# A change to a kernel

A Trainium2 kernel in raw Bass. Each change is traced through the code before it is run; then its result is given, and at the end why.

## The inputs

From the reference program:

~~~python
kernel_name = 'mk_conv_seq_d1_conv_nchw64_c0af1e'
_drawn_inputs = setup_inputs
def setup_inputs(seed: int = 0):
    np.random.seed(seed)
    _w = jnp.asarray
    def _rec_inputs():
        import jax
        import jax.numpy as jnp
        _gk = jax.random.key(seed)
        x = -0.000125 + 0.9999 * jax.random.normal(jax.random.fold_in(_gk, 1), (2, 64, 512, 512), jnp.float32)
        return x
    x = _rec_inputs()
    def _L0_conv_setup():
        import jax, jax.numpy as jnp
        import numpy as np
        from jax import lax
        _REC_LO = np.array([0.23037781330885523, 0.7148465705525415, 0.6308807679295904, -0.02798376941698385, -0.18703481171888114, 0.030841381835986965, 0.032883011666982945, -0.010597401784997278], dtype=np.float32)
        _DEC_LO = _REC_LO[::-1].copy()
        _DEC_HI = (_REC_LO * np.array([-1.0, 1.0] * 4, dtype=np.float32)).copy()
        _FLEN = 8
        _K = 0.1
        _LN_EPS = 1e-05
        def _dwt_last(x):
            pad = [(0, 0)] * (x.ndim - 1) + [(_FLEN - 1, _FLEN - 1)]
            xe = jnp.pad(x, pad, mode='symmetric')[..., 1:]
            L = xe.shape[-1]
            lhs = xe.reshape(-1, 1, L)
            rhs = jnp.stack([jnp.asarray(_DEC_LO[::-1]), jnp.asarray(_DEC_HI[::-1])])[:, None, :]
            y = lax.conv_general_dilated(lhs, rhs, window_strides=(2,), padding='VALID')
            y = y.reshape(x.shape[:-1] + (2, y.shape[-1]))
            return (y[..., 0, :], y[..., 1, :])
        def _dwt_axis(x, axis):
            x = jnp.swapaxes(x, axis, -1)
            a, d = _dwt_last(x)
            return (jnp.swapaxes(a, axis, -1), jnp.swapaxes(d, axis, -1))
        key = jax.random.key(seed)
        k1, k2, k3 = jax.random.split(key, 3)
        B, C, H, W = (2, 64, 512, 512)
        x = jax.random.normal(k1, (B, C, H, W), dtype=jnp.float32)
        conv_w = jax.random.normal(k2, (C, C), dtype=jnp.float32) * (1.0 / np.sqrt(C))
        conv_b = jax.random.normal(k3, (C,), dtype=jnp.float32) * 0.01
        ln_w = jnp.ones((C,), dtype=jnp.float32)
        ln_b = jnp.zeros((C,), dtype=jnp.float32)
        return {'x': x, 'conv_w': conv_w, 'conv_b': conv_b, 'ln_w': ln_w, 'ln_b': ln_b}
    _L0_conv_all = _L0_conv_setup()
    _L0_conv_in = {k: v for k, v in _L0_conv_all.items() if k in ('conv_w', 'conv_b', 'ln_w', 'ln_b', )}
    del _L0_conv_all
    return {
        "x": x,
        "L0_conv_conv_w": _L0_conv_in["conv_w"],
        "L0_conv_conv_b": _L0_conv_in["conv_b"],
        "L0_conv_ln_w": _L0_conv_in["ln_w"],
        "L0_conv_ln_b": _L0_conv_in["ln_b"],
    }
def setup_inputs(seed=0):
    import zlib
    import numpy as np
    out = dict(_drawn_inputs(seed))
    spreads = {'L0_conv_ln_w': (1.0, 0.2), 'L0_conv_ln_b': (0.0, 0.1)}
    factors = {'L0_conv_conv_b': 5.937}
    for name, (base, spread) in spreads.items():
        noise = np.random.default_rng([zlib.crc32(name.encode()), seed]).standard_normal(out[name].shape)
        drawn = base * np.exp(spread * noise) if base else spread * noise
        out[name] = jnp.asarray(drawn.astype(out[name].dtype))
    for name, factor in factors.items():
        out[name] = (out[name] * factor).astype(out[name].dtype)
    return out
~~~

## The kernel

This version passes the check below. Parts that the changes do not touch are left out, as marked.

~~~python
from contextlib import ExitStack
import concourse.bass as bass
from concourse import mybir
import numpy as np
F32 = mybir.dt.float32
F32R = mybir.dt.float32r
ALU = mybir.AluOpType
ACT = mybir.ActivationFunctionType
AX = mybir.AxisListType
B, C, H, W = 2, 64, 512, 512
P = 128
NIMG = B * C
TAPS = 8
L = (H + TAPS - 1) // 2
NB = H // P
BW = P // 2 + 3
HB = 64
QW = HB // 2 + 3
HALF = P + 3
MAIN = 2 * P
TAIL = L - MAIN
TIMG = 16
TROWS = 6
TP = TROWS * TIMG
TGROUP = 64
NTAIL = NIMG // TGROUP
LAGS = 10
K_GATE = 0.1
LN_EPS = 1e-5
GATE_ONE = 1.0 + 1e-8 / K_GATE ** 2
MB = 64
MPAD = L + 2
SEG = [(0, 103), (103, 103), (206, 102), (308, 102), (410, 102)]
SEGLOW = [0, 51, 103, 155, L - MB]
NSEG = len(SEG)
PAIRS = L + 1
RG = 4
TPS = B * RG
GPS = TPS // 2
STEPS = PAIRS // RG
TRIPS = STEPS // 2
WCOLS = 4 * RG // 2
CHUNKS = 2
CW = W // CHUNKS
QUAD = P // 4
LOW = QUAD // 2
YSQ = 8
XB = 4
PB = 2
M_LAG = 7
Z_LAG = 5
LAG = TPS + 6
# ... lines 53 to 71 left out
    last = np.zeros((P, TP), np.float32)
    last[0:TP] = tail.reshape(TP, TP)
    return np.concatenate((bands.reshape(P, -1), sums.reshape(P, -1), last), axis=1)
def lerp(n):
    s = (n + 0.5) * L / H - 0.5
    i = int(np.floor(s))
    f = s - i
    return i, (0.0 if i < 0 else 1.0 if i + 1 >= L else 1.0 - f), (1.0 if i < 0 else 0.0 if i + 1 >= L else f)
def column_upsampler():
    up = np.zeros((2, MB, W), np.float32)
    for (w0, n), low in zip(SEG, SEGLOW):
        for w in range(w0, w0 + n):
            i, a, b = lerp(w)
            for k, v in ((i, a), (i + 1, b)):
                if v:
                    up[:, k - low, w] = v
    return up.reshape(2 * MB, W)
def first_row(pair):
    return (8097 * pair - 2000) // 4096
def row_weights():
    f = np.zeros((2, C, PAIRS // 2, 2, 2), np.float32)
    seen = np.zeros(H, int)
    for pair in range(PAIRS):
        for g in range(2):
            h = tile_row(pair) + g
            i, a, b = lerp(h)
            if i + 1 == pair:
                seen[h] += 1
                f[pair % 2, :, pair // 2, :, g] = -a, -b
    assert (seen == 1).all()
    return f.reshape(P, 2 * PAIRS)
def tile_row(pair):
    return 0 if pair == 0 else H - 2 if pair == PAIRS - 1 else first_row(pair)
def selectors():
    p = np.arange(P)
    mean = np.zeros((P, TPS // 2, QUAD), np.float32)
    spread = np.zeros((P, TPS, P), np.float32)
    for t in range(TPS):
        for at in (0, LOW):
            mean[p, t // 2, at + 2 * (t // 2) + p // C] = 1.0 / C
            for chunk in range(CHUNKS):
                spread[QUAD * (2 * chunk + t % 2) + at + 2 * (t // 2) + p // C, t, p] = 1.0
    minus_low = -(p % QUAD >= LOW).astype(np.float32)[:, None]
    return mean, spread, minus_low
def build(nc, x, conv_wt, conv_b, ln_w, ln_b, c_bands, c_up, c_rows, c_mean, c_spread, c_low, out):
    m_dram = nc.dram_tensor("m_scratch", (NIMG, MPAD, L), F32, kind="Internal").ap()
    nb, ns = NB * 2 * BW, NB * 4 * BW
    x_tail = x.rearrange("b (k j i) h w -> i (b k j) h w", i=TIMG, j=TGROUP // TIMG)
    x_img = x.rearrange("b c (q p) w -> (b c) p q w", p=P)
    x_rows_of = x.rearrange("b c h w -> b h c w")
    out_rows_of = out.rearrange("b c h w -> b h c w")
    with ExitStack() as ctx:
        def sb(name, shape, dt=F32):
            return ctx.enter_context(nc.sbuf_tensor(name, shape, dt))
        def sem(name):
            return ctx.enter_context(nc.semaphore(name))
        bands = sb("bands", [P, NB, 2, BW])
        sums = sb("sums", [P, NB, 2, 2, BW])
        tail_band = sb("tail_band", [TP, TP])
        up_w = sb("up_w", [P, W])
        rows_f = sb("rows_f", [P, 2 * PAIRS])
        mean_sel = sb("mean_sel", [P, TPS // 2, QUAD])
        spread_sel = sb("spread_sel", [P, TPS, P], F32R)
        minus_low = sb("minus_low", [P, 1])
        gate_one = sb("gate_one", [P, 1])
        ln_eps = sb("ln_eps", [P, 1])
        zero_row = sb("zero_row", [P, L])
        w_t = sb("w_t", [P, C])
        w_sum = sb("w_sum", [P, 1])
        w_cent = sb("w_cent", [P, C])
        b_rows = sb("b_rows", [P, C])
        b_sum = sb("b_sum", [P, 1])
        b_col = sb("b_col", [P, 1])
        b_cent = sb("b_cent", [P, 1])
        b_scaled = sb("b_scaled", [P, 1])
        lnw_col = sb("lnw_col", [P, 1])
        lnb_col = sb("lnb_col", [P, 1])
        rec = sb("rec", [P, 2, 4, HALF])
        resid = sb("resid", [P, 4, HALF])
        scaled = sb("scaled", [P, 2, 2, HALF])
        x_rows = sb("x_rows", [P, 2, B, RG // 2, 2, W])
        m_out = sb("m_out", [P, 2, 2, L])
        m_rows = sb("m_rows", [P, B, 3, L])
        row_w = sb("row_w", [P, 2, GPS // B, 2, 2])
        q_sb = sb("q_sb", [P, 2, len(SEG), P])
        y_sq = sb("y_sq", [P, YSQ, W])
        y = sb("y", [P, 2, TPS, W])
        z = sb("z", [P, 2, TPS, W])
        def part(tensor, rows, at, shape):
            dims = [chr(ord("a") + i) for i in range(len(tensor.shape) - 1)]
            flat = tensor[:].rearrange(f"p {' '.join(dims)} -> p ({' '.join(dims)})")
            n = int(np.prod(shape))
            to = [chr(ord("a") + i) for i in range(len(shape))]
            ap = flat[0:rows, at:at + n].rearrange(f"p ({' '.join(to)}) -> p {' '.join(to)}",
                                                   **dict(zip(to[:-1], shape[:-1])))
            return ap, at + n
        x_in, _ = part(y, P, 0, (PB, NB, W))
        hfilt, _ = part(x_rows, P, 2 * TPS * W - 2 * NB * 2 * MAIN, (2, NB, 2, MAIN))
        spread_in, _ = part(x_rows, P, 0, (TPS, P))
        sd, at = part(z, P, 0, (XB, 2, 2, 2, HALF))
        energy, at = part(z, P, at, (4, HALF))
        logd, at = part(z, P, at, (4, HALF))
        sq, at = part(z, P, at, (2, 2, 2, HALF))
        x_last, _ = part(y, TP, PB * NB * W, (NIMG // TIMG, W))
        var = sb("var", [P, CW])
        lvar = sb("lvar", [P, CW])
# ... lines 178 to 183 left out
        banks = ctx.enter_context(nc.psum_tensor("banks", [P, 8, 512], F32))
# ... lines 185 to 194 left out
        tail_stored = sem("tail_stored")
        first_done = sem("first_done")
        upper_done = [sem(f"upper_done{j}") for j in range(4)]
        unit_open = sem("unit_open")
        h_done = sem("h_done")
        h_copied = [sem(f"h_copied{q}") for q in range(NB)]
        w_done = sem("w_done")
        sd_done = [sem(f"sd_done{k}") for k in range(2)]
        folded = sem("folded")
        sq_done = sem("sq_done")
        energy_done = sem("energy_done")
        log_done = sem("log_done")
        rec_done = sem("rec_done")
        resid_done = sem("resid_done")
        scaled_done = sem("scaled_done")
        m_done = sem("m_done")
        xr_landed = [[sem(f"xr_landed{b}{i}") for i in range(RG // 2)] for b in range(B)]
        mr_landed = [sem(f"mr_landed{b}") for b in range(B)]
        z_stored = [[[sem(f"z_stored{g}{b}{i}") for i in range(2)] for b in range(B)] for g in range(2)]
        wr_done = sem("wr_done")
        mixed = sem("mixed")
        low_scaled = sem("low_scaled")
        q_made = sem("q_made")
        y_done = sem("y_done")
        ysq_done = sem("ysq_done")
        y_copied = sem("y_copied")
        v_done = sem("v_done")
        var_done = sem("var_done")
        lvar_done = sem("lvar_done")
        rtry_done = sem("rtry_done")
        vr_done = sem("vr_done")
        vrr_done = sem("vrr_done")
        rstd_done = sem("rstd_done")
        rhi_done = sem("rhi_done")
        r_done = sem("r_done")
        half_spread = sem("half_spread")
        bc_done = [sem(f"bc_done{t}") for t in range(2)]
        norm_done = sem("norm_done")
        relu_done = [sem(f"relu_done{b}") for b in range(B)]
        NCONST = 10
        WREADY = 1
        block = ctx.enter_context(nc.Block())
        def h_bank(q):
            return banks[:, q, :].rearrange("p (f n) -> p f n", f=2)
        def w_bank(v):
            return banks[:, 4 + v, 0:2 * HALF].rearrange("p (s n) -> p s n", s=2)
        def w_banks(blk):
            return banks[:, 4 + 2 * blk:6 + 2 * blk, 0:2 * HALF].rearrange("p h (s n) -> p h s n", s=2)
        def y_bank(t):
            return banks[:, t % 4, :]
        def mixed_low(k):
            return banks[:, k % 4, 0:NSEG * C].rearrange("p (s c) -> p s c", s=NSEG)
        mixed_high = banks[:, 5, 0:NSEG * C].rearrange("p (s c) -> p s c", s=NSEG)
        def q_row(k, g):
            return q_sb[:, k // 2 % 2, :, g * C:(g + 1) * C]
        v_bank = banks[:, 4, 0:CW]
        def z_tile(k):
            return z[:, k // TPS % 2, k % TPS, :]
        def bc_bank(t):
            return banks[:, 6 + t % 2, :]
        @block.sync
        def _(sp):
            def load_image(i, u, h):
                cols = slice(W // 2 * h, W // 2 * h + W // 2)
                sp.dma_start(x_in[:, u, :, cols], x_img[i, :, :, cols]).then_inc(x_landed[u][h], 16)
            sp.dma_start(bands[:].rearrange("p q f n -> p (q f n)"), c_bands[:, 0:nb]).then_inc(bands_in, 16)
            for i in range(PB):
                for h in range(2):
                    load_image(i, i, h)
            sp.dma_start(sums[:].rearrange("p q f s n -> p (q f s n)"), c_bands[:, nb:nb + ns]).then_inc(sums_in, 16)
            def load_constants():
                tables = ((up_w[:], c_up), (rows_f[:], c_rows), (mean_sel[:], c_mean), (spread_in, c_spread),
                          (minus_low[:], c_low), (w_t[:], bass.AP(conv_wt.tensor, 0, [[0, 2], [C, C], [1, C]])),
                          (b_col[:], bass.AP(conv_b.tensor, 0, [[0, 2], [1, C], [1, 1]])),
                          (lnw_col[:], bass.AP(ln_w.tensor, 0, [[0, 2], [1, C], [1, 1]])),
                          (lnb_col[:], bass.AP(ln_b.tensor, 0, [[0, 2], [1, C], [1, 1]])),
                          (b_rows[:], bass.AP(conv_b.tensor, 0, [[0, P], [1, C]])))
                for dst, src in tables:
                    sp.dma_start(dst, src).then_inc(const_in, 16)
            def clear_pads():
                sp.wait_ge(cleared, 1)
                sp.dma_start(m_dram[:, 0, :], zero_row[:]).then_inc(pads_out, 16)
                sp.dma_start(m_dram[:, MPAD - 1, :], zero_row[:]).then_inc(pads_out, 16)
            def load_tail(g):
                sp.dma_start(x_last[:, bass.ds(g, 1), :], x_tail[:, bass.ds(g, 1), H - TROWS:, :].rearrange(
                    "i g r w -> r i (g w)")).then_inc(tail_in, 16)
            def store_m(i, u):
                sp.wait_ge(m_done, 2 * i + 2)
                sp.dma_start(m_dram[i, 1:1 + MAIN, :].rearrange("(k p) n -> p k n", p=P),
                             m_out[:, u]).then_inc(m_stored[u], 16)
            def image(p, k, store=True):
                i = XB * p + k
                sp.wait_ge(h_done, NB * (i - PB) + NB // 2)
                load_image(i, k % PB, 0)
                if store:
                    store_m(i - M_LAG, (k - M_LAG) % 2)
                sp.wait_ge(h_done, NB * (i - PB) + NB)
                load_image(i, k % PB, 1)
            load_constants()
            clear_pads()
            for i in range(PB, 4 * XB):
                image(0, i, store=i >= M_LAG)
                if i == 2 * XB + 1:
                    sp.wait_ge(ready, WREADY)
                    sp.dma_start(tail_band[:], c_bands[0:TP, nb + ns:]).then_inc(tail_in, 16)
            with sp.Fori(4, 4 + NIMG // TIMG) as p:
                for k in range(XB):
# ... lines 302 to 306 left out
            def load_x(step, t):
                b, r = t // RG, t % RG
                pair = RG * step + r
                low = tile_row(pair) if isinstance(step, int) else first_row(pair)
                if not (isinstance(step, int) and step == 0):
                    sp.wait_ge(y_done, TPS * step - TPS + t + 1)
                sp.dma_start(x_rows[r % 2 * C:(r % 2 + 1) * C, 0, b, r // 2],
                             x[b, :, bass.ds(low, 2), :]).then_inc(xr_landed[b][r // 2], 16)
            def load_m(step, b):
                if not (isinstance(step, int) and step == 0):
                    sp.wait_ge(mixed, GPS * step - GPS + GPS // B * (b + 1))
                of_batch = m_dram[b * C:(b + 1) * C]
                for odd in range(2):
                    n = 2 if odd else 3
                    src = of_batch[:, bass.ds(RG * step + odd, n, step=2), :]
                    sp.dma_start(m_rows[odd * C:(odd + 1) * C, b, 0:n], src).then_inc(mr_landed[b], 16)
            sp.wait_ge(pads_out, 32)
            for u in range(2):
                sp.wait_ge(m_stored[u], 16 * (C // 2))
            load_m(0, 0)
            for t in range(TPS):
                load_x(0, t)
            for i in range(NIMG - M_LAG, NIMG):
                store_m(i, i % 2)
            for u in range(2):
                sp.wait_ge(m_stored[u], 16 * (NIMG // 2))
            load_m(0, 1)
            def step(n):
                for t in range(TPS):
                    if t % RG == 0:
                        load_m(n, t // RG)
                    load_x(n, t)
            for n in range(1, 4):
                step(n)
            with sp.Fori(4, STEPS - 1) as n:
                step(n)
            sp.wait_ge(tail_stored, 16 * TAIL * 2 * NTAIL)
            step(STEPS - 1)
        @block.gpsimd
        def _(pool):
            for i in range(NTAIL):
                pool.wait_ge(m_done, 2 * (NIMG + i + 1))
                for blk in range(2):
                    img = TGROUP * i + 2 * TIMG * blk
                    for n in range(TAIL):
                        pool.dma_start(m_dram[img:img + 2 * TIMG, 1 + MAIN + n, :],
                                       m_out[2 * TIMG * n:2 * TIMG * (n + 1), i % 2, blk, :]).then_inc(tail_stored, 16)
            def stored_before(g, b, step, r):
                if not (isinstance(step, int) and RG * step + r < 0):
                    pool.wait_ge(z_stored[g][b][r % 2], 16 * (RG // 2) * step + 16 * (r // 2) + 16)
            def store_row(g, b, step, r, u):
                pair = RG * step + r
                low = tile_row(pair) if isinstance(pair, int) else first_row(pair)
                t = RG * b + r % RG
                pool.dma_start(out[b, :, bass.ds(low + g, 1), :].rearrange("c h w -> c (h w)"),
                               z[g * C:(g + 1) * C, u if r >= 0 else 1 - u, t, :]
                               ).then_inc(z_stored[g][b][r % 2], 16)
            def store_z(step, u, j, last=False):
                b, r = (j // RG, j % RG) if last else (j % B, j // B)
                if not (isinstance(step, int) and step == 0 and r == 0):
                    stored_before(1, b, step, r - 2)
                    stored_before(0, b, step, r - 3)
                    store_row(0, b, step, r - 1, u)
                pool.wait_ge(relu_done[b], 16 * RG * step + 16 * (r + 1))
                store_row(1, b, step, r, u)
            def step(n, u, last=False):
                for j in range(TPS):
                    store_z(n, u, j, last)
            step(0, 0)
            step(1, 1)
            with pool.Fori(1, TRIPS) as p:
                for u in range(2):
                    step(2 * p + u, u)
            step(STEPS - 1, 0, last=True)
            for b in range(B):
                for i in range(2):
                    pool.wait_ge(z_stored[0][b][i], 16 * ((PAIRS - i) // 2))
                    pool.wait_ge(z_stored[1][b][i], 16 * (PAIRS // 2))
        @block.tensor
        def _(pe):
            def h_ready(i4, k, q):
                if q % 2 == 0:
                    pe.wait_ge(x_landed[k][q // 2], 16 * i4 + 16)
                if not (isinstance(i4, int) and PB * i4 + k == 0):
                    for c in (q, q + 1):
                        pe.wait_ge(h_copied[c], PB * i4 + k)
            def w_ready(i4, k, blk):
                if not (isinstance(i4, int) and PB * i4 + k == 0):
                    pe.wait_ge(sd_done[blk], PB * i4 + k)
            def h_part(s, r, q, k):
                rows, at = slice(HB * r, HB * r + HB), HB // 2 * r
                n = min(QW, MAIN - HB * k - at)
                for c in range(2):
                    last = nc.tensor.matmul(h_bank(q)[HB * c:HB * c + HB, :, HB * k + at:HB * k + at + n],
                                            x_in[rows, s, k, P * q + HB * c:P * q + HB * c + HB],
                                            bands[rows, k, :, at:at + n], start=(r == 0 and k == 0),
                                            stop=(r == 1 and k == NB - 1), skip_group_check=True)
                return last
            def w_part(s, r, v, k):
                rows, at = slice(HB * r, HB * r + HB), HB // 2 * r
                blk, q, f = v // 2, 2 * (v % 2) + k // 2, k % 2
                for c in range(2):
                    last = nc.tensor.matmul(w_bank(v)[HB * c:HB * c + HB, :, HB * (k // 2) + at:HB * (k // 2) + at + QW],
                                            hfilt[rows, s % 2, q, 1 - f, P * blk + HB * c:P * blk + HB * c + HB],
                                            sums[rows, q, f, :, at:at + QW], start=(r == 0 and k == 0),
                                            stop=(r == 1 and k == 3), skip_group_check=True)
                return last
            def upper(i4, s, n):
                unit, k = n // 4, n % 4
                i5, v = (i4, s + 1) if s < PB - 1 else (i4 + 1, 0)
                if n % 8 == 0:
                    if unit < NB:
                        h_ready(i5, v, unit)
                    else:
                        w_ready(i4, s, unit // 2 - 2)
                    pe.sem_inc(unit_open, 1)
                last = h_part(v, 0, unit, k) if unit < NB else w_part(s, 0, unit - NB, k)
                if n % 8 == 7:
                    last.then_inc(first_done if isinstance(i4, int) and i4 < 0 else upper_done[n // 8], 1)
            def lower(i4, s, n):
                v, unit, k = (s + 1) % PB, n // 4, n % 4
                if n % 8 == 0:
                    if isinstance(i4, int) and i4 < 0:
                        pe.wait_ge(first_done, n // 8 + 1)
                    else:
                        whole = isinstance(i4, int) and i4 == NIMG // PB - 1 and s == PB - 1
                        pe.wait_ge(upper_done[n // 8], NIMG if whole else PB * i4 + s + 1)
                    pe.sem_inc(unit_open, 1)
                last = h_part(v, 1, unit, k) if unit < NB else w_part(s, 1, unit - NB, k)
                if k == 3:
                    last.then_inc(h_done if unit < NB else w_done, 1)
            def step(i4, s, first=False, after=True):
                for n in range(8 * NB):
                    if after or n >= 4 * NB:
                        upper(i4, s, n)
                    if n < LAGS and not first:
                        if s:
                            lower(i4, s - 1, 8 * NB - LAGS + n)
                        else:
                            lower(i4 - 1, PB - 1, 8 * NB - LAGS + n)
                    elif n >= LAGS and (after or n >= 4 * NB + LAGS):
                        lower(i4, s, n - LAGS)
# ... lines 449 to 469 left out
            def h_tail(i):
                for q in range(NB):
                    pe.wait_ge(h_copied[q], NIMG + i)
                    for j in range(TGROUP // TIMG):
                        o = banks[:, q, 0:TGROUP // TIMG * TP].rearrange("p (f k n j i) -> p f k n j i", f=2, k=2, n=TAIL, j=2)
                        last = nc.tensor.matmul(o[:, :, j // 2, :, j % 2],
                                                x_last[:, TGROUP // TIMG * i + j, P * q:P * q + P],
                                                tail_band[:].rearrange("p (f n i) -> p f n i", f=2, n=TAIL),
                                                start=True, stop=True)
                    last.then_inc(h_done, 1)
# ... lines 480 to 498 left out
            def mix_m(n, k):
# ... lines 500 to 505 left out
                if not (isinstance(n, int) and n == 0 and k == 0):
                    pe.wait_ge(q_made, 2 * GPS * n + k)
                pe.sem_inc(unit_open, 1)
                for s, low in enumerate(SEGLOW):
# ... lines 510 to 516 left out
            def conv_x(n, k):
                b, r = k // RG, k % RG
                pe.wait_ge(xr_landed[b][r // 2], 32 * n + 32)
                pe.wait_ge(low_scaled, 2 * GPS * n + k + 2)
                if not (isinstance(n, int) and n == 0 and k < 4):
                    pe.wait_ge(y_copied, TPS * n + k - 2)
# ... lines 523 to 529 left out
            def up(n, k):
                if isinstance(n, int) and n == STEPS - 1 and k == TPS - 2:
                    pe.wait_ge(q_made, 2 * GPS * n + k + 2)
                    pe.sem_inc(unit_open, 1)
                for s, (w0, cols) in enumerate(SEG):
# ... lines 535 to 543 left out
            def variances(n, k):
                pe.wait_ge(ysq_done, TPS * n + k + 2)
                if k == 0 and not (isinstance(n, int) and n == 0):
                    pe.wait_ge(var_done, n)
                for chunk in range(CHUNKS):
                    for t in range(2):
                        at = QUAD * (2 * chunk + t)
                        last = nc.tensor.matmul(v_bank[at:at + QUAD, :], mean_sel[:, k // 2, :],
                                                y_sq[:, (k + t) % YSQ, CW * chunk:CW * chunk + CW],
                                                start=(k == 0), stop=(k == TPS - 2))
                last.then_inc(v_done, 1)
            def spread(n, k, part, u=0):
                if part == 0:
# ... lines 557 to 563 left out
                for r in range(2):
                    rows, tile = slice(HB * r, HB * r + HB), r ^ part
                    nc.tensor.matmul(bc_bank(tile)[:, CW * r:CW * r + CW], spread_sel[rows, k + tile, :],
                                     r_parts[rows, u, :], start=True, stop=True, skip_group_check=True
                                     ).then_inc(bc_done[tile] if part else half_spread, 1)
            def step(n, last=False):
                for k in range(0, TPS, 2):
                    conv_x(n, k)
                    if not (last and k == TPS - 2):
                        mix_m(n, k + 2)
                    up(n, k)
                    back, t = (n - 1 + (k - LAG + TPS) // TPS), (k - LAG) % TPS
                    spreads = not (isinstance(back, int) and back < 0)
                    if spreads:
                        spread(back, t, 0)
                    if k:
                        variances(n, k - 2)
                    elif not (isinstance(n, int) and n == 0):
                        variances(n - 1, TPS - 2)
                    if spreads:
                        spread(back, t, 1)
# ... lines 585 to 602 left out
        def _(act):
            nc.scalar.preload_act_table_set("natural_log_exp_and_others")
            act.wait_ge(cleared, 1)
            def copy_h(i4, s, q, n=2 * MAIN):
                i = XB * i4 + s
                act.wait_ge(h_done, NB * i + q + 1)
                if q == 1 and not (isinstance(i, int) and i < 2):
                    act.wait_ge(w_done, 4 * i - 4)
                nc.scalar.copy(hfilt[:, s % 2, q].rearrange("p f n -> p (f n)")[:, 0:n], banks[:, q, 0:n]
                               ).then_inc(h_copied[q], 1)
            def copy_sd(i4, s, blk):
                i = XB * i4 + s
                act.wait_ge(w_done, 4 * i + 2 * blk + 2)
                if blk == 0 and not (isinstance(i, int) and i < XB):
                    act.wait_ge(scaled_done, i - XB + 1)
                nc.scalar.copy(sd[:, s, blk].rearrange("p h s n -> p h (s n)"),
                               banks[:, 4 + 2 * blk:6 + 2 * blk, 0:2 * HALF]).then_inc(sd_done[blk], 1)
            def squares(i4, s):
                i = XB * i4 + s
                act.wait_ge(folded, i + 1)
                if not (isinstance(i, int) and i == 0):
                    act.wait_ge(energy_done, i)
                nc.scalar.activation(sq, sd[:, s], ACT.Square, scale=0.5 ** 0.5 / K_GATE).then_inc(sq_done, 1)
            def log(i4, s):
                i = XB * i4 + s
                act.wait_ge(energy_done, i + 1)
                if not (isinstance(i, int) and i == 0):
                    act.wait_ge(rec_done, i)
                nc.scalar.activation(logd, energy, ACT.Ln, bias=gate_one[:]).then_inc(log_done, 1)
            def exp(i4, s):
                i = XB * i4 + s
                act.wait_ge(log_done, i + 1)
                if not (isinstance(i, int) and i < 2):
                    act.wait_ge(m_done, 2 * i - 2)
                nc.scalar.activation(rec[:, s % 2], logd, ACT.Exp, scale=-1.0).then_inc(rec_done, 1)
            def ago(i4, s, n):
                return (i4, s - n) if s >= n else (i4 - 1, s - n + XB)
            def step(i4, s, after=True):
                one, two = (not (isinstance(i4, int) and XB * i4 + s < n) for n in (1, 2))
                ahead = ago(i4 + 1, s, XB - 1)
                if one:
                    copy_sd(*ago(i4, s, 1), 1)
                if two:
                    squares(*ago(i4, s, 2))
                if after:
                    copy_h(*ahead, 1)
                if after:
                    copy_h(*ahead, 3)
                if two:
                    log(*ago(i4, s, 2))
                    exp(*ago(i4, s, 2))
                copy_sd(i4, s, 0)
# ... lines 655 to 674 left out
            def scale_low(p, k):
                if k % TPS == 0:
                    act.wait_ge(wr_done, 2 * p + k // TPS + 1)
                act.wait_ge(mixed, TPS * p + k // 2 + 1)
                if not (isinstance(p, int) and p == 0 and k < 4):
                    act.wait_ge(y_done, 2 * TPS * p + k - 2)
                w = row_w[:, k // TPS % 2, k % RG // 2, 0]
                for g in range(2):
                    nc.scalar.mul(q_row(k, g), mixed_low(k), w[:, g:g + 1]).then_inc(low_scaled, 1)
            def square_y(p, k):
                act.wait_ge(y_done, 2 * TPS * p + k + 1)
                if k % 2 == 0 and not (isinstance(p, int) and p == 0 and k < YSQ):
                    act.wait_ge(v_done, TPS * p + (k - YSQ) // 2 + 1)
                nc.scalar.activation(y_sq[:, k % YSQ, :], y_bank(k), ACT.Square, bias=b_cent[:]
                                     ).then_inc(ysq_done, 1)
                if not (isinstance(p, int) and p == 0):
                    act.wait_ge(norm_done, 2 * TPS * p + k - 2 * TPS + 1)
                nc.scalar.activation(y[:, k // TPS, k % TPS, :], y_bank(k), ACT.Identity, scale=lnw_col[:],
                                     bias=b_scaled[:]).then_inc(y_copied, 1)
            def log_var(n):
                act.wait_ge(v_done, GPS * n + GPS)
                nc.scalar.activation(lvar[:], v_bank, ACT.Ln, bias=ln_eps[:]).then_inc(lvar_done, 1)
            def exp_var(n):
                act.wait_ge(lvar_done, n + 1)
                if not (isinstance(n, int) and n == 0):
                    act.wait_ge(rstd_done, n)
                nc.scalar.activation(r_try[:], lvar[:], ACT.Exp, scale=-0.5).then_inc(rtry_done, 1)
            def trip(p, first=False, last=False):
                tiles = TPS if last else 2 * TPS
                for k in range(0, tiles, 2):
                    for t in (k - 2, k - 1):
                        if t >= 0:
                            square_y(p, t)
                        elif not first:
                            square_y(p - 1, 2 * TPS + t)
                        if t % TPS == 0 and not (first and t == 0):
                            log_var(2 * p + t // TPS - 1)
                    if not (last and k == tiles - 2):
                        scale_low(p, k + 2)
                    if first and k == 2:
                        squares(NIMG // XB, 0)
                    if first and k == 6:
                        log(NIMG // XB, 0)
                        exp(NIMG // XB, 0)
                        squares(NIMG // XB, 1)
                    if first and k == 10:
                        log(NIMG // XB, 1)
                        exp(NIMG // XB, 1)
                    if k % TPS == 2 and not (first and k < TPS):
                        exp_var(2 * p + k // TPS - 1)
            act.wait_ge(ready, WREADY)
            scale_low(0, 0)
            trip(0, first=True)
            trip(1)
            with act.Fori(2, TRIPS) as p:
                trip(p)
            trip(TRIPS, last=True)
            square_y(TRIPS, TPS - 2)
            square_y(TRIPS, TPS - 1)
            log_var(STEPS - 1)
            exp_var(STEPS - 1)
            for k in range(TPS - LAG + 2, TPS):
                act.wait_ge(norm_done, 2 * TPS * TRIPS + k + 1)
                nc.scalar.activation(z_tile(k), z_tile(k), ACT.Relu, bias=lnb_col[:]
                                     ).then_inc(relu_done[k % TPS // RG], 16)
        @block.vector
        def _(dve):
            nc.vector.memset(gate_one[:], GATE_ONE)
            nc.vector.memset(ln_eps[:], LN_EPS)
            nc.vector.memset(zero_row[:], 0.0).then_inc(cleared, 1)
            def copy_h(i4, s, q, n=2 * MAIN):
                i = XB * i4 + s
                dve.wait_ge(h_done, NB * i + q + 1)
                if q == 0 and not (isinstance(i, int) and i < 2):
                    dve.wait_ge(w_done, 4 * i - 4)
                nc.vector.tensor_copy(hfilt[:, s % 2, q].rearrange("p f n -> p (f n)")[:, 0:n], banks[:, q, 0:n]
                                      ).then_inc(h_copied[q], 1)
            def fold(i4, s):
                for done in sd_done:
                    dve.wait_ge(done, XB * i4 + s + 1)
                nc.vector.tensor_tensor(sd[:, s, :, 1, :, 0:HALF - P], sd[:, s, :, 0, :, P:HALF],
                                        sd[:, s, :, 1, :, 0:HALF - P], ALU.add).then_inc(folded, 1)
            def energies(i4, s):
                i = XB * i4 + s
                dve.wait_ge(sq_done, i + 1)
                if not (isinstance(i, int) and i == 0):
                    dve.wait_ge(resid_done, i)
                parts = sq.rearrange("p k h s n -> p (k h) s n")
                nc.vector.tensor_tensor(energy, parts[:, :, 0], parts[:, :, 1], ALU.add).then_inc(energy_done, 1)
            def gate(i4, s, part):
                i, u = XB * i4 + s, s % 2
                if part == 0:
                    dve.wait_ge(rec_done, i + 1)
                    nc.vector.scalar_tensor_tensor(resid[:], energy, GATE_ONE, rec[:, u],
                                                   ALU.add, ALU.mult).then_inc(resid_done, 1)
                if part == 1:
                    dve.wait_ge(resid_done, i + 1)
                    nc.vector.scalar_tensor_tensor(scaled[:].rearrange("p k h n -> p (k h) n"), resid[:], -2.0,
                                                   sd[:, s].rearrange("p k h s n -> p (k h) s n")[:, :, 0],
                                                   ALU.add, ALU.mult).then_inc(scaled_done, 1)
# ... lines 775 to 783 left out
            def ago(i4, s, n):
                return (i4, s - n) if s >= n else (i4 - 1, s - n + XB)
            def step(i4, s, after=True):
                one, two, three = (not (isinstance(i4, int) and XB * i4 + s < n) for n in (1, 2, 3))
                ahead = ago(i4 + 1, s, XB - 1)
                if after:
                    copy_h(*ahead, 0)
                if three:
                    gate(*ago(i4, s, 3), 0)
                if two:
                    energies(*ago(i4, s, 2))
                if after:
                    copy_h(*ahead, 2)
                if three:
                    gate(*ago(i4, s, 3), 1)
                    gate(*ago(i4, s, 3), 2)
                if one:
                    fold(*ago(i4, s, 1))
# ... lines 802 to 808 left out
            nc.vector.reduce_sum(w_sum[:], w_t[:], AX.X)
            nc.vector.reduce_sum(b_sum[:], b_rows[:], AX.X).then_inc(dve_chain, 1)
            dve.wait_ge(dve_chain, 1)
            nc.vector.scalar_tensor_tensor(w_cent[:], w_sum[:].to_broadcast([P, C]), -1.0 / C, w_t[:],
# ... lines 813 to 815 left out
            dve.wait_ge(dve_chain, 2)
            nc.vector.tensor_tensor(b_scaled[:], b_cent[:], lnw_col[:], ALU.mult).then_inc(ready, 1)
            with dve.Fori(2, last) as p:
                for s in range(XB):
# ... lines 820 to 832 left out
            for i in range(NTAIL):
                fold(last + 1, i)
            def row_weights_of(p, u):
                nc.vector.tensor_copy(row_w[:, u].rearrange("p r j g -> p (r j g)"),
                                      rows_f[:, bass.ds((2 * p + u) * WCOLS, WCOLS)]).then_inc(wr_done, 1)
            def relu(p, k):
                dve.wait_ge(norm_done, 2 * TPS * p + k + 1)
                zt = z_tile(k)
                nc.vector.tensor_scalar(zt, zt, lnb_col[:], 0.0, ALU.add, ALU.max
                                        ).then_inc(relu_done[k % TPS // RG], 16)
            def add_high(p, k):
                w = row_w[:, k // TPS % 2, k % RG // 2, 1]
                for g in range(2):
                    dve.wait_ge(mixed, TPS * p + k // 2 + 1)
                    dve.wait_ge(low_scaled, 2 * TPS * p + k + g + 1)
                    nc.vector.scalar_tensor_tensor(q_row(k, g), mixed_high, w[:, g:g + 1], q_row(k, g),
                                                   ALU.mult, ALU.add).then_inc(q_made, 1)
            def read_variance(n, first):
                dve.wait_ge(lvar_done, n + 1)
                if not first:
                    dve.wait_ge(vr_done, n)
                nc.vector.tensor_scalar(var[:], v_bank, LN_EPS, None, ALU.add).then_inc(var_done, 1)
            def newton(n, part):
                if part == 0:
                    dve.wait_ge(rtry_done, n + 1)
                    dve.wait_ge(var_done, n + 1)
                    nc.vector.tensor_tensor(vr[:], var[:], r_try[:], ALU.mult).then_inc(vr_done, 1)
                if part == 1:
                    dve.wait_ge(vr_done, n + 1)
                    nc.vector.scalar_tensor_tensor(vrr[:], vr[:], -0.5, r_try[:],
                                                   ALU.mult, ALU.mult).then_inc(vrr_done, 1)
                if part == 2:
                    dve.wait_ge(vrr_done, n + 1)
                    nc.vector.scalar_tensor_tensor(rstd[:], vrr[:], 1.5, r_try[:],
                                                   ALU.add, ALU.mult).then_inc(rstd_done, 1)
            def split_r(n, u, part):
                if part == 0:
                    dve.wait_ge(rstd_done, n + 1)
                    if not (isinstance(n, int) and n == 0):
                        dve.wait_ge(r_done, n)
                    nc.vector.tensor_copy(r_hi[:], rstd[:]).then_inc(rhi_done, 1)
                if part == 1:
                    dve.wait_ge(rhi_done, n + 1)
                    if u == 0 and not (isinstance(n, int) and n == 0):
                        for done in bc_done:
                            dve.wait_ge(done, GPS * n)
                    nc.vector.scalar_tensor_tensor(r_parts[:, u, :], r_hi[:].bitcast(F32), minus_low[:], rstd[:],
                                                   ALU.mult, ALU.add).then_inc(r_done, 1)
            def normalise(p, k):
                k2, step = k % (2 * TPS), 2 * p + k // TPS
                dve.wait_ge(bc_done[k % 2], TPS * p + k // 2 + 1)
                dve.wait_ge(y_copied, 2 * TPS * p + k + 1)
                if not (isinstance(step, int) and step < 2):
                    r = k2 % RG
                    for g in range(2):
                        dve.wait_ge(z_stored[g][k2 % TPS // RG][r % 2],
                                    16 * (RG // 2) * step + 16 * (r // 2 + 1) - 16 * RG)
                nc.vector.tensor_tensor(z_tile(k), bc_bank(k), y[:, k2 // TPS, k2 % TPS, :], ALU.mult).then_inc(norm_done, 1)
            def trip(p, first=False, last=False):
                tiles = TPS if last else 2 * TPS
                for k in range(0, tiles, 2):
                    u, at = k // TPS, k % TPS
                    n = 2 * p + u - 1
                    stats = not (first and k < TPS)
                    behind = ([(p, t) for t in (k - LAG, k - LAG + 1)] if k >= LAG else
                              [(p - 1, t + 2 * TPS) for t in (k - LAG, k - LAG + 1)] if not first else [])
                    if not (last and k == tiles - 2):
                        add_high(p, k + 2)
                    if first and k == 4:
                        energies(NIMG // XB, 0)
                    if first and k in (8, 12):
                        for part in range(3):
                            gate(NIMG // XB, k // 4 - 2, part)
                    if first and k == 8:
                        energies(NIMG // XB, 1)
                    for back, t in behind:
                        normalise(back, t)
                    if at == 2 and not last:
                        row_weights_of(p + u, 1 - u)
                    if stats and at == 2:
                        for part in range(3):
                            newton(n, part)
                        split_r(n, 0, 0)
                    if stats and at == 4:
                        split_r(n, 0, 1)
                    for j, (back, t) in enumerate(behind):
                        if j == 1 and stats and at == 0:
                            read_variance(n, first)
                        relu(back, t)
                    if not behind and stats and at == 0:
                        read_variance(n, first)
            row_weights_of(0, 0)
            add_high(0, 0)
            trip(0, first=True)
            trip(1)
            with dve.Fori(2, TRIPS) as p:
                trip(p)
            trip(TRIPS, last=True)
            for k in range(TPS - LAG, TPS):
                if k == -2:
                    read_variance(STEPS - 1, False)
                    for part in range(3):
                        newton(STEPS - 1, part)
                    for part in range(2):
                        split_r(STEPS - 1, 1, part)
                normalise(TRIPS, k)
                if k == TPS - LAG + 1:
                    for t in (k - 1, k):
                        relu(TRIPS, t)
_INS = ['x', 'L0_conv_conv_w', 'L0_conv_conv_b', 'L0_conv_ln_w', 'L0_conv_ln_b']
_OUTS = [((B, C, H, W), 'float32')]
def kernel(**inputs):
# ... lines 945 to 955 left out
    for name, a in given:
        a = _np.ascontiguousarray(a)
        arrays[f"in_{name}_dram"] = a
        args.append(nc.dram_tensor(f"in_{name}_dram", a.shape, _mybir.dt.from_np(a.dtype), kind="ExternalInput").ap())
    for i, (shape, dtype) in enumerate(_OUTS):
        dt = _mybir.dt.from_np(_np.dtype(dtype))
        args.append(nc.dram_tensor(f"out_{i}_dram", shape, dt, kind="ExternalOutput").ap())
# ... lines 963 to 967 left out
~~~

## The check

Each version is built for the chip and then run in the instruction-level simulator with its race detector on. The run must end, and the outputs must be finite and agree with the reference within bounds. A version can fail by a data race, a semaphore race, a deadlock, NaN or inf, wrong values, a read of memory that it has not written, or a refusal by the build. The simulator fills memory that was never written with NaN and refuses most reads of bytes that still belong to an earlier tile.

## Change 1, to the kernel above

~~~diff
--- before.py
+++ after.py
@@ -134,7 +134,6 @@
         spread_sel = sb("spread_sel", [P, TPS, P], F32R)
         minus_low = sb("minus_low", [P, 1])
         gate_one = sb("gate_one", [P, 1])
-        ln_eps = sb("ln_eps", [P, 1])
         zero_row = sb("zero_row", [P, L])
         w_t = sb("w_t", [P, C])
         w_sum = sb("w_sum", [P, 1])
@@ -210,6 +209,7 @@
         m_done = sem("m_done")
         xr_landed = [[sem(f"xr_landed{b}{i}") for i in range(RG // 2)] for b in range(B)]
         mr_landed = [sem(f"mr_landed{b}") for b in range(B)]
+        z_last = [[sem(f"z_last{g}{i}") for i in range(2)] for g in range(2)]
         z_stored = [[[sem(f"z_stored{g}{b}{i}") for i in range(2)] for b in range(B)] for g in range(2)]
         wr_done = sem("wr_done")
         mixed = sem("mixed")
@@ -342,6 +342,25 @@
                 step(n)
             sp.wait_ge(tail_stored, 16 * TAIL * 2 * NTAIL)
             step(STEPS - 1)
+            def store_row(g, r):
+                n, u = (STEPS - 1, 0) if r >= 0 else (STEPS - 2, 1)
+                low = tile_row(RG * (STEPS - 1) + r)
+                sp.dma_start(out[B - 1, :, low + g:low + g + 1, :].rearrange("c h w -> c (h w)"),
+                             z[g * C:(g + 1) * C, u, RG * (B - 1) + r % RG, :]).then_inc(z_last[g][r % 2], 16)
+            sp.wait_ge(relu_done[B - 1], 16 * RG * (STEPS - 1))
+            for r in range(RG):
+                for g, before in ((1, r - 2), (0, r - 3)):
+                    if before >= g - 1:
+                        sp.wait_ge(z_last[g][before % 2], 16)
+                    else:
+                        sp.wait_ge(z_stored[g][B - 1][before % 2],
+                                   16 * (RG // 2) * (STEPS - 1) + 16 * (before // 2) + 16)
+                store_row(0, r - 1)
+                sp.wait_ge(relu_done[B - 1], 16 * RG * (STEPS - 1) + 16 * (r + 1))
+                store_row(1, r)
+            for g in range(2):
+                for i in range(2):
+                    sp.wait_ge(z_last[g][i], 32)
         @block.gpsimd
         def _(pool):
             for i in range(NTAIL):
@@ -370,7 +389,7 @@
                 pool.wait_ge(relu_done[b], 16 * RG * step + 16 * (r + 1))
                 store_row(1, b, step, r, u)
             def step(n, u, last=False):
-                for j in range(TPS):
+                for j in range(RG if last else TPS):
                     store_z(n, u, j, last)
             step(0, 0)
             step(1, 1)
@@ -380,8 +399,9 @@
             step(STEPS - 1, 0, last=True)
             for b in range(B):
                 for i in range(2):
-                    pool.wait_ge(z_stored[0][b][i], 16 * ((PAIRS - i) // 2))
-                    pool.wait_ge(z_stored[1][b][i], 16 * (PAIRS // 2))
+                    by_sp = RG // 2 if b == B - 1 else 0
+                    pool.wait_ge(z_stored[0][b][i], 16 * ((PAIRS - i) // 2 - by_sp))
+                    pool.wait_ge(z_stored[1][b][i], 16 * (PAIRS // 2 - by_sp))
         @block.tensor
         def _(pe):
             def h_ready(i4, k, q):
@@ -692,8 +712,8 @@
                 nc.scalar.activation(y[:, k // TPS, k % TPS, :], y_bank(k), ACT.Identity, scale=lnw_col[:],
                                      bias=b_scaled[:]).then_inc(y_copied, 1)
             def log_var(n):
-                act.wait_ge(v_done, GPS * n + GPS)
-                nc.scalar.activation(lvar[:], v_bank, ACT.Ln, bias=ln_eps[:]).then_inc(lvar_done, 1)
+                act.wait_ge(var_done, n + 1)
+                nc.scalar.activation(lvar[:], var[:], ACT.Ln).then_inc(lvar_done, 1)
             def exp_var(n):
                 act.wait_ge(lvar_done, n + 1)
                 if not (isinstance(n, int) and n == 0):
@@ -707,8 +727,6 @@
                             square_y(p, t)
                         elif not first:
                             square_y(p - 1, 2 * TPS + t)
-                        if t % TPS == 0 and not (first and t == 0):
-                            log_var(2 * p + t // TPS - 1)
                     if not (last and k == tiles - 2):
                         scale_low(p, k + 2)
                     if first and k == 2:
@@ -721,6 +739,7 @@
                         log(NIMG // XB, 1)
                         exp(NIMG // XB, 1)
                     if k % TPS == 2 and not (first and k < TPS):
+                        log_var(2 * p + k // TPS - 1)
                         exp_var(2 * p + k // TPS - 1)
             act.wait_ge(ready, WREADY)
             scale_low(0, 0)
@@ -740,7 +759,6 @@
         @block.vector
         def _(dve):
             nc.vector.memset(gate_one[:], GATE_ONE)
-            nc.vector.memset(ln_eps[:], LN_EPS)
             nc.vector.memset(zero_row[:], 0.0).then_inc(cleared, 1)
             def copy_h(i4, s, q, n=2 * MAIN):
                 i = XB * i4 + s
@@ -848,9 +866,10 @@
                     nc.vector.scalar_tensor_tensor(q_row(k, g), mixed_high, w[:, g:g + 1], q_row(k, g),
                                                    ALU.mult, ALU.add).then_inc(q_made, 1)
             def read_variance(n, first):
-                dve.wait_ge(lvar_done, n + 1)
+                dve.wait_ge(v_done, GPS * n + GPS)
                 if not first:
                     dve.wait_ge(vr_done, n)
+                    dve.wait_ge(lvar_done, n)
                 nc.vector.tensor_scalar(var[:], v_bank, LN_EPS, None, ALU.add).then_inc(var_done, 1)
             def newton(n, part):
                 if part == 0:
@@ -915,12 +934,10 @@
                         split_r(n, 0, 0)
                     if stats and at == 4:
                         split_r(n, 0, 1)
-                    for j, (back, t) in enumerate(behind):
-                        if j == 1 and stats and at == 0:
-                            read_variance(n, first)
+                    if stats and at == 0:
+                        read_variance(n, first)
+                    for back, t in behind:
                         relu(back, t)
-                    if not behind and stats and at == 0:
-                        read_variance(n, first)
             row_weights_of(0, 0)
             add_high(0, 0)
             trip(0, first=True)
~~~

### Trace

1. The diff, hunk by hunk.
 - `ln_eps` (SBUF `[P,1]`) loses its allocation.
 - `z_last[g][i]`, four semaphores, are added.
 - The sync block gains `store_row` and a four-turn loop after `step(STEPS - 1)`. It reads `z`, writes `out[B-1]`, and waits on `relu_done[1]`, `z_stored[*][1][*]` and `z_last`.
 - The pool's last step runs `RG` turns, and its final waits drop by `by_sp`.
 - `log_var` reads `var` after `var_done` instead of `v_bank` after `v_done`, and moves to just before `exp_var`.
 - The `ln_eps` memset goes.
 - `read_variance` waits on `v_done` and `lvar_done >= n`, and moves ahead of both relus.

2. Constants: L = 259, PAIRS = 260, STEPS = 65, TRIPS = 32, TPS = 8, GPS = 4, LAG = 14. The last step is 64, with z slot 0; step 63 uses slot 1.

3. `ln_eps`: its only printed reader was the old `log_var`. The `cleared` increment stays on the `zero_row` memset, behind the `gate_one` memset as before. The new activation has no bias operand, like the existing `exp_var`. It reads fp32 SBUF and writes fp32 SBUF, which ScalarE may do.

4. Which rows does the pool now leave to SP? With `last`, `b, r = j // RG, j % RG`, so j = 0..3 gives b = 0, r = 0..3. For b = 1 the pool's last turn is step 63, r = 3. It has stored g=1 for pairs 0..255 and g=0 for pairs 0..254. SP's loop stores g=0 for r-1 = -1,0,1,2 (pairs 255..258) and g=1 for pairs 256..259. Nothing is lost or doubled: the old code never stored g=0 of pair 259 either.

5. SP addresses: `store_row(0, -1)` takes u = 1, tile `4 + (-1)%4` = 7, and row `tile_row(255)`, which is the pool's `1 - u` case. For r >= 0, u = 0 and the tile is 4 + r. For pair 259 `low` is 510, so g=1 writes row 511. Shapes are `[64, 512]` on both sides, a plain copy without a cast, so the SP queue may issue it.

6. Are the SP waits reachable and tight?
 - r=0: g=1, before=-2: `-2 >= 0` fails, so `z_stored[1][1][0] >= 2048-16+16 = 2048`. Even pairs 0..254 number 128, giving 2048. g=0, before=-3: `z_stored[0][1][1] >= 2048-32+16 = 2032`. Odd pairs 1..253 number 127, giving 2032.
 - r=1: `z_stored[1][1][1] >= 2048` (odd pairs through 255) and `z_stored[0][1][0] >= 2048` (even pairs through 254).
 - r=2: `0 >= 0` selects `z_last[1][0] >= 16`, raised at r=0; `-1 >= -1` selects `z_last[0][1] >= 16`, raised by pair 255 at r=0.
 - r=3: `z_last[1][1]` and `z_last[0][0]`, both raised at r=1.

 Each is reached by stores already issued. The final four waits for 32 match two stores per semaphore.

7. Could two DMAs in flight share a semaphore? The Trainium skill's DMA page warns that a semaphore shared by two DMAs in flight can reach a count before either has landed. The second increment of `z_last[0][1]` comes at r=2, after its 16 was awaited; `z_last[1][0]` likewise at r=2; `z_last[0][0]` and `z_last[1][1]` at r=3. So each value has one source.

8. Output rows overlap between pairs: pair p-1 with g=1 may write the row that pair p with g=0 then overwrites. Are those ordered across queues? Pair 255 g=0 follows the wait for pair 254 g=1 (`z_stored[1][1][0]` 2048). Pair 256 g=0 follows `z_stored[1][1][1]` 2048. Pairs 257 and 258 follow `z_last[1][0]` and `z_last[1][1]`. A completion semaphore is the order needed, and every overlap has one.

9. Does SP read finished z? `relu_done[1] >= 4096` is 256 relus, all of step 63's b=1 tiles. Then 4096+16(r+1) precedes `store_row(1, r)`, and g=0 of tile r is stored a turn later. `normalise` writes slot 1 for the last time in step 63, so no later write hits these bytes.

10. Pool's final waits for b=1: g=0, i=0: 16*(130-2) = 2048; i=1: 16*(129-2) = 2032; g=1: 16*128 = 2048. They equal the totals of step 6. For b=0 they are unchanged. DVE's own `z_stored` waits at step 64 reach only step 62's stores, all the pool's.

11. `v_bank` (bank 4): DVE reads after `v_done >= 4n+4`, the fourth group of step n. PE's next write, `variances(n+1, 0)`, waits `var_done >= n+1`, raised by that read. ACT no longer touches the bank, so no pair of engines meets there.

12. `var`: the writer at n waits `vr_done >= n` and `lvar_done >= n`, covering both readers of n-1 (`newton` part 0 and the Ln). At n=0 `first` skips both and there is no earlier reader. Readers at n wait `var_done >= n+1`. `lvar`: Ln at n follows `var_done` n+1, hence `vr_done` n, hence `rtry_done` n, so the Exp of n-1 has finished reading.

13. Did the dropped `lvar_done >= n+1` on DVE order anything else? `row_weights_of` at `at == 2` has no wait and overwrites a slot that ACT's `scale_low` of the previous step read. `add_high(p, 4)` runs just before and waits for `low_scaled` of tile 4 of the current step, which follows all those reads on ACT. `newton` still waits `rtry_done` before it uses `r_try`.

14. Can ACT and DVE wait on each other? First occurrence, n=0:
 - DVE k=8: `add_high(10)` needs `scale_low(10)` (ACT k=8); gate 0 needs the Exp of ACT k=6; `energies(..., 1)` needs squares of ACT k=6; then `read_variance(0)` needs `v_done` 4.
 - PE gives that at step 1, k=0, after `ysq_done` 8, which ACT makes at k=8.
 - ACT k=10: squares tiles 8 and 9, `scale_low(12)`, log 1 (energy already made), then `log_var(0)` waits `var_done` 1.
 - DVE k=10: `add_high(12)` needs `scale_low(12)`, placed before `log_var`; `newton` then needs `exp_var(0)`.

 It proceeds.

15. Middle trip, n+1 at k=0: DVE before `read_variance(n)` needs `scale_low(2)` (ACT k=0) and `bc_done` for tiles 2,3 of step n-1. PE makes `v_done` between the parts of that spread. ACT's tiles 6 and 7 are squared at k=0, ahead of its wait at k=2. Parts of `spread` and `mix_m` are left out, so their waits are not judged.

16. Tail: ACT squares tiles 6,7 of step 64, then `log_var(64)` waits `var_done` 65. DVE reaches `read_variance(64)` at k=-2 after `normalise` of k=-6..-3 and relus -6,-5. These need `y_copied` (already made), spreads of step 63, and step 61's stores. The latest of those, g=0 of r=3, is issued in pool step 62 after a relu DVE has done. No ACT relu of the tail is needed first. PE's printed tail is cut, but DVE's old wait at this place already needed the same `v_done` 260.

17. Indices: old `log_var` at t=8 (k=10) was n=0; new at k=10 gives 0+1-1 = 0. The last trip at k=2 gives 63 in both. Values: Ln(var + LN_EPS) is the same function; unused rows have zero selector columns, giving Ln(1e-5), finite.

18. Weighing: no fault was met. The riskiest new access is SP's g=0 store of pair 255 into `out`, next to the pool's earlier stores. It is closed by `sp.wait_ge(z_stored[g][B - 1][before % 2], ...)` at 2048, together with `relu_done[B - 1]` at 4096. The remaining doubt lies in the unseen PE tail. The forecast is that the version will pass.

Verdict before the run: it passes the check (chance of passing: 90 in 100).

### Result

The version passed the check. It also gave the right result on a Trainium2 chip.

## Why change 1 passed

A near version failed with a data race:

~~~text
RaceCondition: Single-core race (core 0)
READ(z) without proper synchronization with prior op WRITE(z) which is Activation instruction #2604, but this READ is only synchronized with Activation instructions through #2603. The current op is SDMA packets on HWDGE queue of SP (qSPDynamicHW) engines 0,1,2,3,4,5,6,7,8,9,10,11,12,13,14,15 (#1187 on engine 0).
Prior Instruction I-4151 : ACT Activation out=[dt.float32@z_set+7680:[[8192, 128], [1, 512]]] in=[dt.float32@z_set+7680:[[8192, 128], [1, 512]], dt.float32@lnb_col_set:[[1, 128], [1, 1]], 1, 0] func=ActivationFunctionType.Relu  update:S[relu_done1]+=16
[cut]
~~~

From that version to this one:

~~~diff
--- before.py
+++ after.py
@@ -210,4 +210,5 @@
         xr_landed = [[sem(f"xr_landed{b}{i}") for i in range(RG // 2)] for b in range(B)]
         mr_landed = [sem(f"mr_landed{b}") for b in range(B)]
+        z_last = [[sem(f"z_last{g}{i}") for i in range(2)] for g in range(2)]
         z_stored = [[[sem(f"z_stored{g}{b}{i}") for i in range(2)] for b in range(B)] for g in range(2)]
         wr_done = sem("wr_done")
@@ -346,12 +347,19 @@
                 low = tile_row(RG * (STEPS - 1) + r)
                 sp.dma_start(out[B - 1, :, low + g:low + g + 1, :].rearrange("c h w -> c (h w)"),
-                             z[g * C:(g + 1) * C, u, RG * (B - 1) + r % RG, :]).then_inc(z_stored[g][B - 1][r % 2], 16)
+                             z[g * C:(g + 1) * C, u, RG * (B - 1) + r % RG, :]).then_inc(z_last[g][r % 2], 16)
+            sp.wait_ge(relu_done[B - 1], 16 * RG * (STEPS - 1))
             for r in range(RG):
                 for g, before in ((1, r - 2), (0, r - 3)):
-                    sp.wait_ge(z_stored[g][B - 1][before % 2],
-                               16 * (RG // 2) * (STEPS - 1) + 16 * (before // 2) + 16)
+                    if before >= g - 1:
+                        sp.wait_ge(z_last[g][before % 2], 16)
+                    else:
+                        sp.wait_ge(z_stored[g][B - 1][before % 2],
+                                   16 * (RG // 2) * (STEPS - 1) + 16 * (before // 2) + 16)
                 store_row(0, r - 1)
                 sp.wait_ge(relu_done[B - 1], 16 * RG * (STEPS - 1) + 16 * (r + 1))
                 store_row(1, r)
+            for g in range(2):
+                for i in range(2):
+                    sp.wait_ge(z_last[g][i], 32)
         @block.gpsimd
         def _(pool):
@@ -392,6 +400,7 @@
             for b in range(B):
                 for i in range(2):
-                    pool.wait_ge(z_stored[0][b][i], 16 * ((PAIRS - i) // 2))
-                    pool.wait_ge(z_stored[1][b][i], 16 * (PAIRS // 2))
+                    by_sp = RG // 2 if b == B - 1 else 0
+                    pool.wait_ge(z_stored[0][b][i], 16 * ((PAIRS - i) // 2 - by_sp))
+                    pool.wait_ge(z_stored[1][b][i], 16 * (PAIRS // 2 - by_sp))
         @block.tensor
         def _(pe):
~~~

The riskiest point is SP's first store, `store_row(0, r - 1)` at r = 0. It reads pair 255, tile 7 of z slot 1. In the pool's loop that store followed, in program order, an earlier turn's wait for the tile's relu (step 63, r = 3, b = 1). SP has no such turn. The passing version supplies it: `sp.wait_ge(relu_done[B - 1], 16 * RG * (STEPS - 1))`, 4096, which is 256 relus and so all of step 63's b = 1 tiles.

The near version lacks that line. Its r = 0 waits on `z_stored` cover g=1 stores through pair 254 only. The message fits: z_set+7680 is 15 * 512, slot 1, tile 7, written by the ACT `Relu` of the tail loop at k = -1, and the read is on SP's queue. "Only synchronized … through #2603" is likely the relu of pair 254.

The rule comes from the message: a DMA read of what another engine wrote needs a wait that covers its writer. `z_last` also keeps SP's completions apart from the pool's, and `by_sp` lowers the pool's totals to match. The shared counter of the near version is a separate concern; its own fault is not run.

On the statistics side, `var_done`, `vr_done` and `lvar_done` order each reuse of `var` and `v_bank`.

The trace in hindsight. The forecast was right. Steps 6 and 9 decided it. Step 18 named the right store, the g=0 store of pair 255, but weighed its write into `out`; the near version's message concerns its read of `z`, which step 9 closed by 4096 on `relu_done[B - 1]`.

Recounted: 2048 and 2032 in steps 6 and 10, 256 relus in step 9, `v_done` 260 and `var_done` 65 in step 16.

Step 15 and the tail in step 16 rested partly on left-out PE lines (`spread`, `mix_m`, the end of the block). The pass settles that the order ends without deadlock; the chip run gave the right result too.

To carry over. When part of a store loop moves to another queue, list what earlier turns on the old queue had already waited for, above all where a turn stores the previous turn's tile. The first turn on the new queue needs a wait that covers that tile's producer.
